# Reuse of the softmax probability buffer on the Pool engine in a semaphore-synchronised window-attention pipeline

A Trainium2 kernel in raw Bass, reviewed for correctness before it was run.

## The reference

~~~python
import numpy as np
import jax
import jax.numpy as jnp
def _softmax(x, axis=-1):
    return jax.nn.softmax(x, axis=axis)
def _gelu(x):
    return jax.nn.gelu(x, approximate=True)
def _silu(x):
    return jax.nn.silu(x)
def _sigmoid(x):
    return jax.nn.sigmoid(x)
def _layernorm(x, axis=-1, eps=1e-5):
    m = jnp.mean(x, axis=axis, keepdims=True)
    v = jnp.var(x, axis=axis, keepdims=True)
    return (x - m) / jnp.sqrt(v + eps)
def _scatter_add(tgt, idx, src, axis=0):
    return tgt.at[idx].add(src)
def _segment_sum(src, seg, n):
    return jax.ops.segment_sum(src, seg, n)
kernel_name = 'mk_conv_preact_d1_conv_nchw256_336103'
def setup_inputs(seed: int = 0):
    np.random.seed(seed)
    _w = jnp.asarray
    def _rec_inputs():
        import jax
        import jax.numpy as jnp
        _gk = jax.random.key(seed)
        x = -0.0002091 + 1 * jax.random.normal(jax.random.fold_in(_gk, 1), (32, 256, 56, 56), jnp.float32)
        return x
    x = _rec_inputs()
    def _L0_conv_setup():
        import jax, jax.numpy as jnp
        import numpy as np
        WS = 7
        HEADS = 4
        DH = 64
        SCALE = DH ** (-0.5)
        def _forward(x, qk_w, v_w):
            B, C, H, W = x.shape
            pad_b = (WS - H % WS) % WS
            pad_r = (WS - W % WS) % WS
            x = jnp.pad(x, ((0, 0), (0, 0), (0, pad_b), (0, pad_r)))
            Hp, Wp = (H + pad_b, W + pad_r)
            n1, n2 = (Hp // WS, Wp // WS)
            qk = jnp.einsum('bchw,oc->bohw', x, qk_w)
            v = jax.nn.relu(jnp.einsum('bchw,oc->bohw', x, v_w))
            def part_r(t):
                b, c = t.shape[:2]
                return t.reshape(b, c, WS, n1, WS, n2).transpose(0, 3, 5, 1, 2, 4).reshape(b * n1 * n2, c, WS, WS)
            def merge_r(t, b):
                c = t.shape[1]
                return t.reshape(b, n1, n2, c, WS, WS).transpose(0, 3, 4, 1, 5, 2).reshape(b, c, Hp, Wp)
            def part_c(t):
                b, c = t.shape[:2]
                return t.reshape(b, c, n1, WS, n2, WS).transpose(0, 2, 4, 1, 3, 5).reshape(b * n1 * n2, c, WS, WS)
            def merge_c(t, b):
                c = t.shape[1]
                return t.reshape(b, n1, n2, c, WS, WS).transpose(0, 3, 1, 4, 2, 5).reshape(b, c, Hp, Wp)
            def win_attn(qk_win, v_win):
                bw = qk_win.shape[0]
                N = WS * WS
                qkr = qk_win.reshape(bw, 2, HEADS, DH, N)
                q = qkr[:, 0].transpose(0, 1, 3, 2)
                k = qkr[:, 1].transpose(0, 1, 3, 2)
                dhv = v_win.shape[1] // HEADS
                vv = v_win.reshape(bw, HEADS, dhv, N).transpose(0, 1, 3, 2)
                attn = jax.nn.softmax(jnp.einsum('bhnd,bhmd->bhnm', q, k) * SCALE, axis=-1)
                o = jnp.einsum('bhnm,bhmd->bhnd', attn, vv)
                return o.transpose(0, 1, 3, 2).reshape(bw, HEADS * dhv, WS, WS)
            o_remote = merge_r(win_attn(part_r(qk), part_r(v)), B)
            o_close = merge_c(win_attn(part_c(qk), part_c(v)), B)
            out = o_remote + o_close
            return out[:, :, :H, :W]
        key = jax.random.key(seed)
        k1, k2, k3 = jax.random.split(key, 3)
        x = jax.random.normal(k1, (32, 256, 56, 56), dtype=jnp.float32)
        qk_w = jax.random.normal(k2, (512, 256), dtype=jnp.float32) * 0.02
        v_w = jax.random.normal(k3, (256, 256), dtype=jnp.float32) * 0.02
        return {'x': x, 'qk_w': qk_w, 'v_w': v_w}
    _L0_conv_all = _L0_conv_setup()
    _L0_conv_in = {k: v for k, v in _L0_conv_all.items() if k in ('qk_w', 'v_w', )}
    del _L0_conv_all
    return {
        "x": x,
        "L0_conv_qk_w": _L0_conv_in["qk_w"],
        "L0_conv_v_w": _L0_conv_in["v_w"],
    }
def reference(x, L0_conv_qk_w, L0_conv_v_w):
    import jax
    import jax.numpy as jnp
    def _L0_conv_ref(x, qk_w, v_w):
        import jax, jax.numpy as jnp
        import numpy as np
        WS = 7
        HEADS = 4
        DH = 64
        SCALE = DH ** (-0.5)
        def _forward(x, qk_w, v_w):
            B, C, H, W = x.shape
            pad_b = (WS - H % WS) % WS
            pad_r = (WS - W % WS) % WS
            x = jnp.pad(x, ((0, 0), (0, 0), (0, pad_b), (0, pad_r)))
            Hp, Wp = (H + pad_b, W + pad_r)
            n1, n2 = (Hp // WS, Wp // WS)
            qk = jnp.einsum('bchw,oc->bohw', x, qk_w)
            v = jax.nn.relu(jnp.einsum('bchw,oc->bohw', x, v_w))
            def part_r(t):
                b, c = t.shape[:2]
                return t.reshape(b, c, WS, n1, WS, n2).transpose(0, 3, 5, 1, 2, 4).reshape(b * n1 * n2, c, WS, WS)
            def merge_r(t, b):
                c = t.shape[1]
                return t.reshape(b, n1, n2, c, WS, WS).transpose(0, 3, 4, 1, 5, 2).reshape(b, c, Hp, Wp)
            def part_c(t):
                b, c = t.shape[:2]
                return t.reshape(b, c, n1, WS, n2, WS).transpose(0, 2, 4, 1, 3, 5).reshape(b * n1 * n2, c, WS, WS)
            def merge_c(t, b):
                c = t.shape[1]
                return t.reshape(b, n1, n2, c, WS, WS).transpose(0, 3, 1, 4, 2, 5).reshape(b, c, Hp, Wp)
            def win_attn(qk_win, v_win):
                bw = qk_win.shape[0]
                N = WS * WS
                qkr = qk_win.reshape(bw, 2, HEADS, DH, N)
                q = qkr[:, 0].transpose(0, 1, 3, 2)
                k = qkr[:, 1].transpose(0, 1, 3, 2)
                dhv = v_win.shape[1] // HEADS
                vv = v_win.reshape(bw, HEADS, dhv, N).transpose(0, 1, 3, 2)
                attn = jax.nn.softmax(jnp.einsum('bhnd,bhmd->bhnm', q, k) * SCALE, axis=-1)
                o = jnp.einsum('bhnm,bhmd->bhnd', attn, vv)
                return o.transpose(0, 1, 3, 2).reshape(bw, HEADS * dhv, WS, WS)
            o_remote = merge_r(win_attn(part_r(qk), part_r(v)), B)
            o_close = merge_c(win_attn(part_c(qk), part_c(v)), B)
            out = o_remote + o_close
            return out[:, :, :H, :W]
        return _forward(x, qk_w, v_w)
    def _gn(v, G=32, eps=1e-5):
        B_, C_, H_, W_ = v.shape
        g = v.reshape(B_, G, C_ // G, H_, W_)
        m = jnp.mean(g, axis=(2, 3, 4), keepdims=True)
        s = jnp.var(g, axis=(2, 3, 4), keepdims=True)
        return ((g - m) / jnp.sqrt(s + eps)).reshape(v.shape)
    def _ln_c(v, eps=1e-6):
        m = jnp.mean(v, axis=1, keepdims=True)
        s = jnp.var(v, axis=1, keepdims=True)
        return (v - m) / jnp.sqrt(s + eps)
    def _ln_t(v, eps=1e-5):
        m = jnp.mean(v, axis=-1, keepdims=True)
        s = jnp.var(v, axis=-1, keepdims=True)
        return (v - m) / jnp.sqrt(s + eps)
    def _to_tokens(v):
        B_, C_, H_, W_ = v.shape
        return v.reshape(B_, C_, H_ * W_).transpose(0, 2, 1)
    def _from_tokens(t, like):
        B_, C_, H_, W_ = like.shape
        return t.transpose(0, 2, 1).reshape(B_, C_, H_, W_)
    x = x + _L0_conv_ref(_gn(x), L0_conv_qk_w, L0_conv_v_w)
    return x
_drawn_inputs = setup_inputs
def setup_inputs(seed=0):
    import zlib
    import numpy as np
    out = dict(_drawn_inputs(seed))
    spreads = {}
    factors = {'L0_conv_qk_w': 8.0}
    for name, (base, spread) in spreads.items():
        noise = np.random.default_rng([zlib.crc32(name.encode()), seed]).standard_normal(out[name].shape)
        drawn = base * np.exp(spread * noise) if base else spread * noise
        out[name] = jnp.asarray(drawn.astype(out[name].dtype))
    for name, factor in factors.items():
        out[name] = (out[name] * factor).astype(out[name].dtype)
    return out
~~~

## The kernel before

This version failed with a data race:

~~~text
RaceCondition: Single-core race (core 0)
WRITE(probs) without proper synchronization with prior op READ(probs) which is Pool instruction #41, but this WRITE is only synchronized with Pool instructions through #39.
Prior Instruction I-11280 :  PL TensorTensor wait:S[s_phi]>=R[Pool_tmp_11277] out=[dt.float16@p_lo_set+1024:[[2048, 64], [128, 8], [1, 49]]] in=[dt.float32@probs_set+392:[[784, 64], [1, 392]], dt.float16@p_hi_set+1024:[[2048, 64], [128, 8], [1, 49]]] op=AluOpType.subtract  update:S[s_plo_a]++1
Current Instruction I-11299 :  PL TensorTensor wait:S[s_rsum]>=R[Pool_tmp_11296] out=[dt.float32@probs_set+392:[[784, 128], [1, 392]]] in=[dt.float32@exps_set+392:[[784, 128], [1, 392]], dt.float32@rsum_set+8:[[16, 128], [1, 8], [0, 49]]] op=AluOpType.mult  update:S[s_norm]++1
~~~

~~~python
import concourse.bass as bass
from concourse import mybir
from contextlib import ExitStack
F32 = mybir.dt.float32
F16 = mybir.dt.float16
ALU = mybir.AluOpType
ACT = mybir.ActivationFunctionType
AX = mybir.AxisListType.X
WS = 7
SIDE = 56
NW = SIDE // WS
PIX = SIDE * SIDE
TOK = WS * WS
SLOT = 64
P = 128
HEADS, DH = 4, 64
TILES = 2
GROUP = NW * TOK
STEPS = 32
ZEROS = 14
LAG_SCORES, LAG_MAX, LAG_SHIFT = 0, 0, 0
LAG_EXP, LAG_SUM, LAG_DIVIDE = 1, 1, 2
LAG_P = 3
LAG_V = 3
LAG_TURN, LAG_PT = 5, 5
LAG_MIX, LAG_OSB, LAG_ADD = 6, 5, 6
LAG_Q, LAG_K, LAG_KPARTS = -2, -2, -3
FIRST = -3
MOST = 6
AHEAD = 10
CH = 448
NCH = PIX // CH
W_TOP = 4.0
GN_EPS = 1e-5
SCALE = DH ** -0.5
def view(a, offset, dims):
    return bass.AP(a.tensor, a.offset + offset, [list(a.ap[0]), *[list(d) for d in dims]])
def window_attention(nc, x, qk_wt, v_wt, sel, grp, out):
    images = x.shape[0]
    x_d = x.rearrange("b (t p) h w -> b t p (h w)", p=P)
    out_d = out.rearrange("b (t p) h w -> b t p (h w)", p=P)
    ctx = ExitStack()
    with ctx:
        def sb(name, shape, dt):
            return ctx.enter_context(nc.sbuf_tensor(name, shape, dt))
        def pb(name, shape, dt=F32):
            return ctx.enter_context(nc.psum_tensor(name, shape, dt))
        def sem(name):
            return ctx.enter_context(nc.semaphore(name))
        img = sb("img", [P, 2, TILES, PIX], F32)
        xn_hi = sb("xn_hi", [P, 2, TILES, NW * NW * SLOT], F16)
        xn_lo = sb("xn_lo", [P, 2, TILES, NW * NW * SLOT], F16)
        q_hi = sb("q_hi", [P, 2, NW, P], F16)
        q_lo = sb("q_lo", [P, 2, NW, P], F16)
        k_hi = sb("k_hi", [P, 2, PIX], F16)
        k_lo = sb("k_lo", [P, 2, PIX], F16)
        w_f = sb("w_f", [P, TILES, 768], F32)
        w_hi = sb("w_hi", [P, TILES, 768], F16)
        w_lo = sb("w_lo", [P, TILES, 768], F16)
        select = sb("select", [P, TOK], F16)
        group_mean = sb("group_mean", [P, P], F32)
        smax = sb("smax", [P, 2, NW], F32)
        shifted = sb("shifted", [P, 2, GROUP], F32)
        exps = sb("exps", [P, 2, GROUP], F32)
        sums = sb("sums", [P, 2, NW], F32)
        rsum = sb("rsum", [P, 2, NW], F32)
        probs = sb("probs", [P, 2, GROUP], F32)
        p_hi = sb("p_hi", [P, 2, NW, P], F16)
        p_lo = sb("p_lo", [P, 2, NW, P], F16)
        pt = sb("pt", [P, 2, 2, GROUP], F16)
        v_hi = sb("v_hi", [P, 2, NW, P], F16)
        v_lo = sb("v_lo", [P, 2, NW, P], F16)
        o_sb = sb("o_sb", [P, 2, GROUP], F32)
        bn = sb("bn", [P, TILES, NCH, 6], F32)
        mv = sb("mv", [P, 2, TILES], F32)
        dev = sb("dev", [P, 3, TILES], F32)
        gstat = sb("gstat", [P, 2, TILES], F32)
        norm = sb("norm", [P, 2, TILES], F32)
        xt = sb("xt", [P, 2, GROUP], F32)
        ext = sb("ext", [P, 8], F32)
        ext_all = sb("ext_all", [P, 8], F32)
        amax = sb("amax", [P, 2], F32)
        inv_w = sb("inv_w", [P, 2], F32)
        rec_w = sb("rec_w", [P, 2], F32)
        mul_w = sb("mul_w", [P, 2], F32)
        sq_w = sb("sq_w", [P, 1], F32)
        exp_scale = sb("exp_scale", [P, 1], F32)
        v_scale = inv_w[:, 1:2]
        half = sb("half", [P, TILES], F32)
        ps_s = pb("ps_s", [P, 512])
        ps_q = pb("ps_q", [P, 512])
        ps_k = pb("ps_k", [P, 512])
        ps_v = [pb(f"ps_v{i}", [P, 512]) for i in range(2)]
        ps_t = pb("ps_t", [P, 2, 512])
        ps_o = pb("ps_o", [P, 512])
        ps_g = ps_k[:, 448:452]
        s_scores, s_max, s_shift, s_exp, s_sum, s_rsum, s_norm = map(
            sem, ("s_scores", "s_max", "s_shift", "s_exp", "s_sum", "s_rsum", "s_norm"))
        s_phi, s_plo_a, s_plo_b, s_turn, s_pt, s_v, s_vhi, s_vlo, s_mix, s_osb, s_add = map(
            sem, ("s_phi", "s_plo_a", "s_plo_b", "s_turn", "s_pt", "s_v", "s_vhi", "s_vlo", "s_mix", "s_osb", "s_add"))
        s_q, s_k, s_qhi, s_qlo, s_khi, s_klo = map(sem, ("s_q", "s_k", "s_qhi", "s_qlo", "s_khi", "s_klo"))
        s_bn, s_mv, s_mean, s_dev1, s_dev2, s_dev, s_var, s_gstat, s_rstd, s_nmean = map(
            sem, ("s_bn", "s_mv", "s_mean", "s_dev1", "s_dev2", "s_dev", "s_var", "s_gstat", "s_rstd", "s_nmean"))
        s_xt, s_xlo = map(sem, ("s_xt", "s_xlo"))
        s_xhi = [sem(f"s_xhi{i}") for i in range(2)]
        s_load = [sem(f"s_load{t}") for t in range(TILES)]
        s_store = [sem(f"s_store{t}") for t in range(TILES)]
        s_const, s_zero, s_zimg, s_half, s_ext, s_all, s_w, s_wprep = map(
            sem, ("s_const", "s_zero", "s_zimg", "s_half", "s_ext", "s_all", "s_w", "s_wprep"))
        block = ctx.enter_context(nc.Block())
        class At:
            def __init__(self, it):
                self.it = it
            def step(self, g):
                return self.it * (2 * STEPS) + (AHEAD + g + 1)
            def keys(self, g):
                return self.it * 32 + (16 * (g // STEPS) + g % STEPS + 1)
            def image(self, m, per=1):
                return self.it * (2 * per) + (m + 1) * per
            def chunk(self, m, n):
                return self.it * 64 + (32 * m + n + 1)
            def high(self, m, n):
                return self.it * 32 + (16 * m + n // 2 + 1)
        def place(g):
            s = g % STEPS
            return (g // STEPS) % 2, s // 16, (s // 2) % 8, s % 2
        def due(j, span):
            return span is None or span[0] <= j < span[1]
        def windows(a, dilated, r):
            if dilated:
                return view(a, SIDE * r, [[1, NW], [NW * SIDE, WS], [NW, WS]])
            return view(a, WS * SIDE * r, [[WS, NW], [SIDE, WS], [1, WS]])
        def tokens(a, dilated, r, w):
            if dilated:
                return view(a, SIDE * r + w, [[NW * SIDE, WS], [NW, WS]])
            return view(a, WS * SIDE * r + WS * w, [[SIDE, WS], [1, WS]])
        def slotted(a, first=0, pitch=SLOT):
            return view(a, first, [[pitch, NW], [1, TOK]])
        def by_window(a):
            return a.rearrange("p (w t) -> p w t", t=TOK)
        def by_row(a):
            return a.rearrange("p (w a b) -> p w a b", w=NW, b=WS)
        STATS = {10: [(0, 0), (0, 1), (0, 2)], 11: [(0, 3), (0, 4)], 12: [(0, 5), (0, 6)],
                 13: [(1, 0), (1, 1), (1, 2)], 14: [(1, 3), (1, 4)], 15: [(1, 5), (1, 6)]}
        AGGREGATE, MEAN, VARIANCE = 16, 17, 18
        FIRST_CHUNK, SPREAD = 19, 18.8
        ORDER = [(int(FIRST_CHUNK + SPREAD * n / 31), n // 16, n % 16 // 2, n % 2) for n in range(32)]
        assert all(step - LAG_V >= 16 * kind + 2 * r + 1 for step, kind, r, t in ORDER)
        assert ORDER[31][0] < STEPS + LAG_ADD
        BEFORE = sum(step < STEPS for step, *_ in ORDER)
        def chunk_of(dil, r):
            return 16 * dil + 2 * r + 1
        def chunks(g, odd, span):
            s = g % STEPS
            return [(g // STEPS + (step < STEPS), n, kind, r, t) for n, (step, kind, r, t) in enumerate(ORDER)
                    if step % STEPS == s and n % 2 == odd and due(g, span)]
        @block.sync
        def _(sp):
            def load(i, t, par):
                sp.dma_start(img[:, par, t, :], x_d[i, t]).then_inc(s_load[t], 16)
            def store(i, t, par):
                sp.dma_start(out_d[i, t], img[:, par, t, :]).then_inc(s_store[t], 16)
            for t in range(TILES):
                load(0, t, 0)
            sp.wait_ge(s_zimg, 1)
            sp.wait_ge(s_add, AHEAD)
            for t in range(TILES):
                load(1, t, 1)
            def image(at, m, nxt):
                sp.wait_ge(s_add, at.step(m * STEPS + STEPS - 1))
                for t in range(TILES):
                    store(at.it * 2 + m, t, m)
                if nxt is not None:
                    for t in range(TILES):
                        sp.wait_ge(s_store[t], at.it * 32 + 16 * (m + 1))
                        load(nxt, t, m)
            with sp.Fori(0, images // 2 - 1) as it:
                for m in range(2):
                    image(At(it), m, it * 2 + (m + 2))
            image(At(images // 2 - 1), 0, images - 1)
            image(At(images // 2 - 1), 1, None)
            for t in range(TILES):
                sp.wait_ge(s_store[t], 16 * images)
        @block.tensor
        def _(pe):
            mm = nc.tensor.matmul
            def three(o, stat, mov, first, last):
                mm(o, stat[0], mov[0], start=first, stop=False)
                mm(o, stat[0], mov[1], start=False, stop=False)
                return mm(o, stat[1], mov[0], start=False, stop=last)
            def project(bank, dil, r, hp, col):
                for c in range(TILES):
                    w = slice(col + P * hp, col + P * hp + P)
                    mov = [slotted(a[:, dil, c, :], r * NW * SLOT) for a in (xn_hi, xn_lo)]
                    last = three(bank[:, 0:GROUP], (w_hi[:, c, w], w_lo[:, c, w]), mov, c == 0, c == TILES - 1)
                return last
            def project_q(at, g):
                m, dil, r, hp = place(g)
                if dil:
                    pe.wait_ge(s_xlo, at.chunk(g // STEPS, chunk_of(dil, r)))
                pe.wait_ge(s_qlo, at.step(g - 1))
                project(ps_q, dil, r, hp, 0).then_inc(s_q, 1)
            def project_k(at, g, wait=True):
                m, dil, r, hp = place(g)
                if hp == 0:
                    pe.wait_ge(s_xlo, at.chunk(g // STEPS, chunk_of(dil, r)))
                if wait:
                    pe.wait_ge(s_klo, at.keys(g) - 1)
                project(ps_k, dil, r, hp, 256).then_inc(s_k, 1)
            def mean(at, m):
                pe.wait_ge(s_mv, at.image(m))
                mm(ps_g[:, 0:2], group_mean[:], mv[:, 0, :], start=True, stop=True).then_inc(s_mean, 1)
            def variance(at, m):
                pe.wait_ge(s_dev, at.image(m))
                mm(ps_g[:, 2:4], group_mean[:], dev[:, 2, :], start=True, stop=True).then_inc(s_var, 1)
            def scores(at, g):
                m, dil, r, hp = place(g)
                pe.wait_ge(s_qlo, at.step(g))
                if not dil:
                    pe.wait_ge(s_klo, at.keys(g))
                pe.wait_ge(s_shift, at.step(g - 1))
                for w in range(NW):
                    f = three(ps_s[:, w * TOK:w * TOK + TOK], (q_hi[:, g % 2, w, :], q_lo[:, g % 2, w, :]),
                              [tokens(a[:, hp, :], dil, r, w) for a in (k_hi, k_lo)], True, True)
                f.then_inc(s_scores, 1)
            def turn(at, g):
                pe.wait_ge(s_plo_a, at.step(g))
                pe.wait_ge(s_plo_b, at.step(g))
                pe.wait_ge(s_pt, at.step(g - 1))
                for k, part in enumerate((p_hi, p_lo)):
                    for w in range(NW):
                        f = mm(ps_t[:, k, w * TOK:w * TOK + TOK], part[:, g % 2, w, :], select[:],
                               start=True, stop=True)
                f.then_inc(s_turn, 1)
            def values(at, g):
                m, dil, r, hp = place(g)
                pe.wait_ge(s_vlo, at.step(g - 2))
                cols = slice(512 + P * hp, 512 + P * hp + P)
                for w in range(0, NW, 2):
                    for c in range(TILES):
                        at_w = slice((r * NW + w) * SLOT, (r * NW + w + 2) * SLOT)
                        f = three(ps_v[g % 2][:, w * DH:w * DH + P], [a[:, dil, c, at_w] for a in (xn_hi, xn_lo)],
                                  (w_hi[:, c, cols], w_lo[:, c, cols]), c == 0, c == TILES - 1)
                f.then_inc(s_v, 1)
            def mix(at, g):
                pe.wait_ge(s_osb, at.step(g - 1))
                pe.wait_ge(s_pt, at.step(g))
                pe.wait_ge(s_vlo, at.step(g))
                for w in range(NW):
                    t = slice(w * TOK, w * TOK + TOK)
                    f = three(ps_o[:, t], (v_hi[:, g % 2, w, :], v_lo[:, g % 2, w, :]),
                              (pt[:, g % 2, 0, t], pt[:, g % 2, 1, t]), True, True)
                f.then_inc(s_mix, 1)
            def step(at, g, span=None):
                if due(g - LAG_K, span) and not place(g - LAG_K)[1]:
                    project_k(at, g - LAG_K, g >= 0 or g > LAG_K)
                if due(g - LAG_MIX, span):
                    mix(at, g - LAG_MIX)
                if due(g - LAG_TURN, span):
                    turn(at, g - LAG_TURN)
                if g % STEPS == MEAN and due(g, span):
                    mean(at, g // STEPS + 1)
                if g % STEPS == VARIANCE and due(g, span):
                    variance(at, g // STEPS + 1)
                if due(g - LAG_V, span):
                    values(at, g - LAG_V)
                if due(g - LAG_SCORES, span):
                    scores(at, g - LAG_SCORES)
                if due(g - LAG_Q, span):
                    project_q(at, g - LAG_Q)
            zero = At(0)
            pe.wait_ge(s_const, 32)
            mean(zero, 0)
            variance(zero, 0)
            pe.wait_ge(s_wprep, 3)
            pe.wait_ge(s_zero, ZEROS)
            for g in range(FIRST, 0):
                step(zero, g, (0, STEPS))
            pe.wait_ge(s_xlo, BEFORE)
            with pe.Fori(0, images // 2) as it:
                for g in range(2 * STEPS):
                    step(At(it), g)
            for g in range(2 * STEPS, 2 * STEPS + MOST):
                step(At(images // 2 - 1), g, (0, 2 * STEPS))
        @block.scalar
        def _(act):
            def copy(o, i):
                return nc.scalar.activation(o, i, ACT.Copy)
            def q_part(at, g):
                act.wait_ge(s_q, at.step(g))
                for h in range(2):
                    o = slice(64 * h, 64 * h + 64)
                    f = copy(slotted(q_hi[o, g % 2, 0, :], 64 * h, P), by_window(ps_q[o, 0:GROUP]))
                f.then_inc(s_qhi, 1)
            def k_part(at, g):
                m, dil, r, hp = place(g)
                act.wait_ge(s_k, at.keys(g))
                copy(windows(k_hi[:, hp, :], dil, r), by_row(ps_k[:, 0:GROUP])).then_inc(s_khi, 1)
            def x_part(at, m, n, kind, r, t):
                act.wait_ge(s_xt, at.chunk(m, n))
                copy(slotted(xn_hi[:, kind, t, :], r * NW * SLOT), by_window(xt[:, n % 2, :])).then_inc(s_xhi[0], 1)
            def p_part(at, g):
                act.wait_ge(s_norm, at.step(g))
                for h in range(2):
                    o = slice(64 * h, 64 * h + 64)
                    f = copy(slotted(p_hi[o, g % 2, 0, :], 64 * h, P), by_window(probs[o, g % 2, :]))
                f.then_inc(s_phi, 1)
            def turned(at, g):
                act.wait_ge(s_turn, at.step(g))
                copy(pt[:, g % 2, :, :], ps_t[:, :, 0:GROUP]).then_inc(s_pt, 1)
            def exp(at, g):
                act.wait_ge(s_shift, at.step(g))
                nc.scalar.activation(exps[:, g % 2, :], shifted[:, g % 2, :], ACT.Exp,
                                     scale=exp_scale[:, 0:1]).then_inc(s_exp, 1)
            def mixed(at, g):
                act.wait_ge(s_mix, at.step(g))
                act.wait_ge(s_add, at.step(g - 2))
                nc.scalar.activation(o_sb[:, g % 2, :], ps_o[:, 0:GROUP], ACT.Copy,
                                     scale=v_scale).then_inc(s_osb, 1)
            def v_part(at, g):
                act.wait_ge(s_v, at.step(g))
                for odd in range(2):
                    for h in range(2):
                        src = ps_v[g % 2][64 * odd:64 * odd + 64, :].rearrange("p (j n) -> p j n", n=P)
                        f = nc.scalar.activation(v_hi[64 * h:64 * h + 64, g % 2, odd::2, DH * h:DH * h + DH],
                                                 src[:, :, DH * h:DH * h + DH], ACT.Relu)
                f.then_inc(s_vhi, 1)
            def step(at, g, span=None):
                if due(g - LAG_PT, span):
                    turned(at, g - LAG_PT)
                if due(g - LAG_P, span):
                    p_part(at, g - LAG_P)
                if due(g - LAG_EXP, span):
                    exp(at, g - LAG_EXP)
                if due(g - LAG_Q, span):
                    q_part(at, g - LAG_Q)
                if due(g - LAG_KPARTS, span) and not place(g - LAG_KPARTS)[1]:
                    k_part(at, g - LAG_KPARTS)
                if due(g - LAG_OSB, span):
                    mixed(at, g - LAG_OSB)
                if due(g - LAG_V, span):
                    v_part(at, g - LAG_V)
                for chunk in chunks(g, 0, span):
                    x_part(at, *chunk)
            act.dma_start(w_f[:, :, 0:512], qk_wt.rearrange("(t p) n -> p t n", p=P)).then_inc(s_w, 16)
            act.dma_start(w_f[:, :, 512:768], v_wt.rearrange("(t p) n -> p t n", p=P)).then_inc(s_w, 16)
            act.dma_start(select[:], sel).then_inc(s_const, 16)
            act.dma_start(group_mean[:], grp).then_inc(s_const, 16)
            zero = At(0)
            act.wait_ge(s_zero, ZEROS)
            for n, (_, kind, r, t) in enumerate(ORDER[:BEFORE]):
                if n % 2 == 0:
                    x_part(zero, 0, n, kind, r, t)
            for g in range(FIRST, 0):
                step(zero, g, (0, STEPS))
            act.wait_ge(s_wprep, 3)
            with act.Fori(0, images // 2) as it:
                for g in range(2 * STEPS):
                    step(At(it), g)
            for g in range(2 * STEPS, 2 * STEPS + MOST):
                step(At(images // 2 - 1), g, (0, 2 * STEPS))
        @block.vector
        def _(dve):
            V = nc.vector
            def q_part(at, g):
                dve.wait_ge(s_qhi, at.step(g))
                for h in range(2):
                    o = slice(64 * h, 64 * h + 64)
                    f = V.tensor_tensor(slotted(q_lo[o, g % 2, 0, :], 64 * h, P), by_window(ps_q[o, 0:GROUP]),
                                        slotted(q_hi[o, g % 2, 0, :], 64 * h, P), ALU.subtract)
                f.then_inc(s_qlo, 1)
            def k_part(at, g):
                m, dil, r, hp = place(g)
                dve.wait_ge(s_khi, at.keys(g))
                V.tensor_tensor(windows(k_lo[:, hp, :], dil, r), by_row(ps_k[:, 0:GROUP]),
                                windows(k_hi[:, hp, :], dil, r), ALU.subtract).then_inc(s_klo, 1)
            def stats(at, m, t, c):
                if c == 0:
                    dve.wait_ge(s_load[t], at.image(m, 16))
                V.bn_stats(bn[:, t, c, :], img[:, m % 2, t, c * CH:c * CH + CH]).then_inc(s_bn, 1)
            def aggregate(at, m):
                for t in range(TILES):
                    f = V.bn_aggr(mv[:, :, t], bn[:, t, :, :])
                f.then_inc(s_mv, 1)
            def deviation(at, m):
                dve.wait_ge(s_mean, at.image(m))
                V.tensor_tensor(dev[:, 0, :], ps_g[:, 0:2], mv[:, 0, :], ALU.subtract)
                V.tensor_scalar(gstat[:, 0, :], ps_g[:, 0:2], -1.0, None, ALU.mult).then_inc(s_dev1, 1)
                dve.wait_ge(s_dev1, at.image(m))
                V.tensor_tensor(dev[:, 1, :], dev[:, 0, :], dev[:, 0, :], ALU.mult).then_inc(s_dev2, 1)
                dve.wait_ge(s_dev2, at.image(m))
                V.tensor_tensor(dev[:, 2, :], dev[:, 1, :], mv[:, 1, :], ALU.add).then_inc(s_dev, 1)
            def group_variance(at, m):
                dve.wait_ge(s_var, at.image(m))
                V.tensor_scalar(gstat[:, 1, :], ps_g[:, 2:4], GN_EPS, None, ALU.add).then_inc(s_gstat, 1)
            def largest(at, g):
                dve.wait_ge(s_scores, at.step(g))
                V.tensor_reduce(smax[:, g % 2, :], by_window(ps_s[:, 0:GROUP]), axis=AX, op=ALU.max).then_inc(s_max, 1)
            def shift(at, g):
                dve.wait_ge(s_max, at.step(g))
                V.tensor_tensor(by_window(shifted[:, g % 2, :]), by_window(ps_s[:, 0:GROUP]),
                                smax[:, g % 2, :].unsqueeze(2).to_broadcast([P, NW, TOK]),
                                ALU.subtract).then_inc(s_shift, 1)
            def total(at, g):
                dve.wait_ge(s_exp, at.step(g))
                V.tensor_reduce(sums[:, g % 2, :], by_window(exps[:, g % 2, :]), axis=AX, op=ALU.add).then_inc(s_sum, 1)
            def inverse(at, g):
                dve.wait_ge(s_sum, at.step(g))
                V.reciprocal(rsum[:, g % 2, :], sums[:, g % 2, :]).then_inc(s_rsum, 1)
            def p_part(at, g):
                o = slice(64, P)
                dve.wait_ge(s_phi, at.step(g))
                V.tensor_tensor(slotted(p_lo[o, g % 2, 0, :], 64, P), by_window(probs[o, g % 2, :]),
                                slotted(p_hi[o, g % 2, 0, :], 64, P), ALU.subtract).then_inc(s_plo_b, 1)
            def normed(at, m, n, kind, r, t, first=False):
                if n == 0:
                    dve.wait_ge(s_nmean, at.image(m))
                if not first or n >= 2:
                    dve.wait_ge(s_xlo, at.chunk(m, n - 2))
                V.tensor_scalar(by_row(xt[:, n % 2, :]), windows(img[:, m % 2, t, :], kind, r), norm[:, 0, t:t + 1],
                                norm[:, 1, t:t + 1], ALU.mult, ALU.add).then_inc(s_xt, 1)
            def x_part(at, m, n, kind, r, t):
                dve.wait_ge(s_xt, at.chunk(m, n))
                V.tensor_copy(slotted(xn_hi[:, kind, t, :], r * NW * SLOT), by_window(xt[:, n % 2, :])).then_inc(s_xhi[1], 1)
            def v_part(at, g):
                dve.wait_ge(s_vhi, at.step(g))
                for odd in range(2):
                    for h in range(2):
                        src = ps_v[g % 2][64 * odd:64 * odd + 64, :].rearrange("p (j n) -> p j n", n=P)
                        at_h = (slice(64 * h, 64 * h + 64), g % 2, slice(odd, NW, 2), slice(DH * h, DH * h + DH))
                        f = V.scalar_tensor_tensor(v_lo[at_h], src[:, :, DH * h:DH * h + DH], 0.0, v_hi[at_h],
                                                   ALU.max, ALU.subtract)
                f.then_inc(s_vlo, 1)
            def step(at, g, span=None):
                if g % STEPS == AGGREGATE and due(g, span):
                    dve.wait_ge(s_bn, at.image(g // STEPS + 1, TILES * NCH))
                if due(g - LAG_MAX, span):
                    largest(at, g - LAG_MAX)
                if due(g - LAG_SUM, span):
                    total(at, g - LAG_SUM)
                if due(g - LAG_SHIFT, span):
                    shift(at, g - LAG_SHIFT)
                if due(g, span):
                    for t, c in STATS.get(g % STEPS, ()):
                        stats(at, g // STEPS + 1, t, c)
                    if g % STEPS == AGGREGATE:
                        aggregate(at, g // STEPS + 1)
                for chunk in chunks(g, 0, span):
                    normed(at, *chunk)
                if due(g - LAG_Q, span):
                    q_part(at, g - LAG_Q)
                if due(g - LAG_P, span):
                    p_part(at, g - LAG_P)
                if due(g - LAG_SUM, span):
                    inverse(at, g - LAG_SUM)
                if due(g - LAG_KPARTS, span) and not place(g - LAG_KPARTS)[1]:
                    k_part(at, g - LAG_KPARTS)
                if due(g, span):
                    if g % STEPS == MEAN:
                        deviation(at, g // STEPS + 1)
                    if g % STEPS == VARIANCE:
                        group_variance(at, g // STEPS + 1)
                for chunk in chunks(g, 1, span):
                    normed(at, *chunk)
                if due(g - LAG_V, span):
                    v_part(at, g - LAG_V)
                for chunk in chunks(g, 1, span):
                    x_part(at, *chunk)
            def zeros(a):
                V.memset(a, 0.0).then_inc(s_zero, 1)
            V.memset(img[:, 1, :, :], 0.0).then_inc(s_zimg, 1)
            zeros(xn_hi[:, :, :, :].bitcast(F32))
            zeros(q_hi[:, :, :].bitcast(F32))
            zeros(p_hi[:, :, :, :].bitcast(F32))
            zeros(pt[:, :, :, :].bitcast(F32))
            zeros(shifted[:, :, :])
            zeros(rsum[:, :, :])
            zeros(o_sb[:, :, :])
            zero = At(0)
            for t in range(TILES):
                for c in range(NCH):
                    stats(zero, 0, t, c)
            dve.wait_ge(s_bn, TILES * NCH)
            aggregate(zero, 0)
            deviation(zero, 0)
            group_variance(zero, 0)
            dve.wait_ge(s_w, 32)
            for n, (cols, op) in enumerate((((0, 512), ALU.max), ((0, 512), ALU.min), ((512, 768), ALU.max), ((512, 768), ALU.min))):
                V.tensor_reduce(ext[:, 2 * n:2 * n + 2], w_f[:, :, cols[0]:cols[1]], axis=AX, op=op).then_inc(s_ext, 1)
            dve.wait_ge(s_all, 1)
            V.tensor_reduce(amax[:], ext_all[:].rearrange("p (a b) -> p a b", b=4), axis=AX, op=ALU.max).then_inc(s_ext, 1)
            dve.wait_ge(s_ext, 5)
            V.tensor_scalar(inv_w[:], amax[:], 1e-30, 1.0 / W_TOP, ALU.max, ALU.mult).then_inc(s_ext, 1)
            dve.wait_ge(s_ext, 6)
            V.reciprocal(mul_w[:], inv_w[:]).then_inc(s_ext, 1)
            V.tensor_tensor(sq_w[:], inv_w[:, 0:1], inv_w[:, 0:1], ALU.mult).then_inc(s_ext, 1)
            dve.wait_ge(s_ext, 8)
            V.tensor_scalar(exp_scale[:], sq_w[:], SCALE, None, ALU.mult).then_inc(s_wprep, 1)
            for n, cols in enumerate(((0, 512), (512, 768))):
                V.tensor_scalar(w_f[:, :, cols[0]:cols[1]], w_f[:, :, cols[0]:cols[1]], mul_w[:, n:n + 1], None,
                                ALU.mult).then_inc(s_ext, 1)
            dve.wait_ge(s_ext, 10)
            V.tensor_copy(w_hi[:], w_f[:]).then_inc(s_wprep, 1)
            dve.wait_ge(s_wprep, 2)
            V.tensor_tensor(w_lo[:], w_f[:], w_hi[:], ALU.subtract).then_inc(s_wprep, 1)
            dve.wait_ge(s_zero, ZEROS)
            for n, (_, kind, r, t) in enumerate(ORDER[:BEFORE]):
                normed(zero, 0, n, kind, r, t, True)
                if n % 2:
                    x_part(zero, 0, n, kind, r, t)
            for g in range(FIRST, 0):
                step(zero, g, (0, STEPS))
            with dve.Fori(0, images // 2) as it:
                for g in range(2 * STEPS):
                    step(At(it), g)
            for g in range(2 * STEPS, 2 * STEPS + MOST):
                step(At(images // 2 - 1), g, (0, 2 * STEPS))
        @block.gpsimd
        def _(pool):
            G = nc.gpsimd
            def scale_of(at, m):
                pool.wait_ge(s_gstat, at.image(m))
                G.tensor_tensor(out=norm[:, 0, :], in0=gstat[:, 1, :], in1=half[:], op=ALU.pow).then_inc(s_rstd, 1)
                pool.wait_ge(s_rstd, at.image(m))
                G.tensor_tensor(out=norm[:, 1, :], in0=gstat[:, 0, :], in1=norm[:, 0, :],
                                op=ALU.mult).then_inc(s_nmean, 1)
            def low(at, m, n, kind, r, t):
                pool.wait_ge(s_xhi[n % 2], at.high(m, n))
                G.tensor_tensor(out=slotted(xn_lo[:, kind, t, :], r * NW * SLOT), in0=by_window(xt[:, n % 2, :]),
                                in1=slotted(xn_hi[:, kind, t, :], r * NW * SLOT), op=ALU.subtract).then_inc(s_xlo, 1)
            def add(at, g):
                m, dil, r, hp = place(g)
                pool.wait_ge(s_osb, at.step(g))
                pool.wait_ge(s_add, at.step(g - 1))
                acc = windows(img[:, m, hp, :], dil, r)
                G.tensor_tensor(out=acc, in0=by_row(o_sb[:, g % 2, :]), in1=acc, op=ALU.add).then_inc(s_add, 1)
            def divide(at, g):
                pool.wait_ge(s_rsum, at.step(g))
                G.tensor_tensor(out=by_window(probs[:, g % 2, :]), in0=by_window(exps[:, g % 2, :]),
                                in1=rsum[:, g % 2, :].unsqueeze(2).to_broadcast([P, NW, TOK]),
                                op=ALU.mult).then_inc(s_norm, 1)
            def p_part(at, g):
                o = slice(0, 64)
                pool.wait_ge(s_phi, at.step(g))
                G.tensor_tensor(out=slotted(p_lo[o, g % 2, 0, :], 0, P), in0=by_window(probs[o, g % 2, :]),
                                in1=slotted(p_hi[o, g % 2, 0, :], 0, P), op=ALU.subtract).then_inc(s_plo_a, 1)
            def step(at, g, span=None):
                if due(g - LAG_DIVIDE, span):
                    divide(at, g - LAG_DIVIDE)
                if due(g - LAG_P, span):
                    p_part(at, g - LAG_P)
                for chunk in chunks(g, 0, span):
                    low(at, *chunk)
                if due(g - LAG_ADD, span):
                    add(at, g - LAG_ADD)
                for chunk in chunks(g, 1, span):
                    low(at, *chunk)
                if g % STEPS == VARIANCE and due(g, span):
                    scale_of(at, g // STEPS + 1)
            G.memset(half[:], -0.5).then_inc(s_half, 1)
            G.memset(xn_lo[:, :, :, :].bitcast(F32), 0.0).then_inc(s_zero, 1)
            G.memset(q_lo[:, :, :].bitcast(F32), 0.0).then_inc(s_zero, 1)
            G.memset(p_lo[:, :, :, :].bitcast(F32), 0.0).then_inc(s_zero, 1)
            G.memset(v_hi[:, :, :, :].bitcast(F32), 0.0).then_inc(s_zero, 1)
            G.memset(v_lo[:, :, :, :].bitcast(F32), 0.0).then_inc(s_zero, 1)
            G.memset(probs[:, :, :], 0.0).then_inc(s_zero, 1)
            G.memset(exps[:, :, :], 1.0).then_inc(s_zero, 1)
            for lag, stages in ((LAG_SCORES, (s_q, s_qhi, s_qlo, s_scores, s_max, s_shift)),
                                (LAG_EXP, (s_exp, s_sum, s_rsum)), (LAG_DIVIDE, (s_norm,)),
                                (LAG_P, (s_phi, s_plo_a, s_plo_b)), (LAG_V, (s_v, s_vhi, s_vlo)), (LAG_TURN, (s_turn, s_pt)),
                                (LAG_MIX, (s_mix, s_add)), (LAG_OSB, (s_osb,))):
                for s in stages:
                    pool.sem_inc(s, AHEAD - lag)
            pool.wait_ge(s_half, 1)
            pool.wait_ge(s_ext, 4)
            G.partition_all_reduce(ext_all[:], ext[:], P, bass.bass_isa.ReduceOp.absmax).then_inc(s_all, 1)
            zero = At(0)
            scale_of(zero, 0)
            for n, (_, kind, r, t) in enumerate(ORDER[:BEFORE]):
                low(zero, 0, n, kind, r, t)
            with pool.Fori(0, images // 2) as it:
                for g in range(2 * STEPS):
                    step(At(it), g)
            for g in range(2 * STEPS, 2 * STEPS + MOST):
                step(At(images // 2 - 1), g, (0, 2 * STEPS))
def kernel(x, L0_conv_qk_w, L0_conv_v_w):
    import numpy as np
    import concourse.bacc as bacc
    from concourse.bass_utils import run_bass_kernel_spmd
    sel = np.zeros((P, TOK), np.float16)
    for h in range(2):
        for a in range(WS):
            for b in range(WS):
                sel[SLOT * h + WS * a + b, WS * a + b] = 1
    grp = np.kron(np.eye(P // 8), np.full((8, 8), 0.125)).astype(np.float32)
    nc = bacc.Bacc("TRN2", target_bir_lowering=False, num_devices=1)
    arrays = {
        "x_dram": np.ascontiguousarray(x),
        "qk_wt_dram": np.ascontiguousarray(np.asarray(L0_conv_qk_w).T),
        "v_wt_dram": np.ascontiguousarray(np.asarray(L0_conv_v_w).T),
        "sel_dram": sel,
        "grp_dram": grp,
    }
    args = [nc.dram_tensor(n, a.shape, mybir.dt.from_np(a.dtype), kind="ExternalInput").ap()
            for n, a in arrays.items()]
    out = nc.dram_tensor("out_dram", arrays["x_dram"].shape, F32, kind="ExternalOutput").ap()
    window_attention(nc, *args, out)
    r = run_bass_kernel_spmd(nc, [arrays], core_ids=[0])
    return r.results[0]["out_dram"]
~~~

## The change

The kernel group-normalises each image, forms Q, K and V in split fp16, runs contiguous and dilated window attention, and adds the result to the image, with five engines pipelined by semaphores. `probs` has two slots, so `divide(g)` overwrites the slot that `p_part(g - 2)` read. The edit makes Pool wait on `s_plo_a` for step `g - 2` before that write, so the low-half subtraction has finished reading.

~~~diff
--- before.py
+++ after.py
@@ -535,8 +535,9 @@
                 acc = windows(img[:, m, hp, :], dil, r)
                 G.tensor_tensor(out=acc, in0=by_row(o_sb[:, g % 2, :]), in1=acc, op=ALU.add).then_inc(s_add, 1)
             def divide(at, g):
                 pool.wait_ge(s_rsum, at.step(g))
+                pool.wait_ge(s_plo_a, at.step(g - 2))
                 G.tensor_tensor(out=by_window(probs[:, g % 2, :]), in0=by_window(exps[:, g % 2, :]),
                                 in1=rsum[:, g % 2, :].unsqueeze(2).to_broadcast([P, NW, TOK]),
                                 op=ALU.mult).then_inc(s_norm, 1)
             def p_part(at, g):
~~~

## The check

The check is the build for the chip, then a run in the instruction-level simulator with its race detector on. The run must end, and the outputs must be finite and agree with the reference within bounds. The ways it can end:

A. it passes
B. a data race: two accesses to the same memory (SBUF, PSUM or DRAM) that nothing orders, a PSUM bank conflict among them
C. a semaphore race: a wait that different increments can meet, or an increment or clear that is not ordered with a wait and can change what the wait sees
D. deadlock or hang: instructions wait on each other for ever, whether the build finds the cycle, the simulator stops, or the run times out
E. NaN or inf turns up in an output or on the way
F. wrong values: finite, but they differ from the reference by more than the check allows
G. a read of memory that was never written or still holds another tile's data, or an access out of bounds
H. the build refuses the kernel: no space, an operand or instruction that the hardware rules do not allow, or a check of the builder such as low-precision accumulation
I. the chip stops the program with an error

## The review, before the run

**The changed wait.** `divide(d)` runs at Pool step d+2 and `p_part(d-2)` at step d+1, so the awaited increment is earlier in Pool's own order and cannot deadlock.
- Counts: `s_plo_a` starts at `AHEAD - LAG_P` = 7. `divide(-2)` needs 7. `divide(-1)` needs 8, which `p_part(-3)` supplies. Each trip adds 64 to both sides, and the epilogue keeps the order.
- Other readers of the slot: ACT is covered by Pool's earlier `s_phi` wait. DVE is covered because its `p_part(d-2)` precedes `inverse(d)`, which posts `s_rsum`.

The reported race is closed.

**Checked and safe.**
- `exps`, `sums`, `rsum`: ACT waits `s_norm(d-2)` in `p_part` before `exp(d)`, and the later stages inherit that.
- `shifted`, `smax`, `ps_s`: ordered by `s_exp(d-1)` and `s_shift(d-1)`.
- `p_hi`, `p_lo`: `turned(d-2)` precedes ACT `p_part(d)`.
- `pt`, `ps_t`, `ps_o`, `o_sb`, `v_hi`, `v_lo`, `ps_v`: each has a wait on its last reader.
- `k_hi` across images: `k_part(32)` writes rows 0–6 while scores 30 and 31 read rows 7, 15, …, 55.
- `ps_g` shares the `ps_k` bank, but steps 17 and 18 lie outside the key steps.
- `s_zero` reaches 7 + 7 = 14. The extra final load brings `s_load` to the 528 that the last dummy statistics need.
- Prologue steps run on zeroed buffers, with `exps` = 1, so no NaN arises.

**Least trusted: `xt` and the counters `s_xt` and `s_xlo`.** The waits assume chunks go in order of n. `step` issues all even chunks before odd ones: `for chunk in chunks(g, 0, span): normed(at, *chunk)`, later `chunks(g, 1, span)`. With `FIRST_CHUNK, SPREAD = 19, 18.8`, the chunk steps are:

| n | 22 | 23 | 24 | 25 | 26 | 27 | 28 | 29 |
|---|---|---|---|---|---|---|---|---|
| step | 32 | 32 | 33 | 34 | 34 | 35 | 35 | 36 |

Steps 34 and 35 each pair an odd n with the next even n, so the even one goes first. The unrolled prologue issues n = 0–21 in order. The inversion first appears at loop g = 2.

*Loop g = 2, DVE.* `s_xt` stands at 25. `normed(26)` makes it 26, then `normed(25)` makes it 27. `x_part(25)` executes `dve.wait_ge(s_xt, at.chunk(m, n))`, which is 26. `normed(26)` meets that, so nothing orders the read of `xt[:, 1, :]` after `normed(25)` wrote it. The `v_part` between them waits only on `s_vhi(-1)`, which does not depend on `normed(25)`. The Trainium skill's VectorE page ("VectorE: DVE Perf Modes") says the pipeline drain does not make a same-engine read-after-write safe. The earlier report shows that the detector does not credit program order within an engine, at least on Pool.

*Loop g = 4, DVE against Pool.* `low` is inverted the same way.
- The increments of `s_xlo` are: `low(26)` 26, `low(25)` 27, `low(28)` 28, `low(27)` 29.
- `normed(29)` waits `at.chunk(m, n - 2)` = 28, which `low(28)` meets.
- It then overwrites `xt[:, 1, :]` while `low(27)` may still be reading it.
- No other chain covers this. DVE's `p_part(1)` leads back only to `divide(1)`, which comes before `low(27)` in Pool's order.

This second race crosses engines, so leniency about DVE's own order would not hide it. The earlier failure struck at Pool g = 1, so neither place had yet been reached.

Step 35's `normed(27)` escapes: `normed(28)` has already waited for 27, which includes `low(25)`.

**Numerics.** The split-fp16 products and max-shifted softmax look sound. In-order DVE timing would probably still give right values at g = 2, so the detector should speak before any value comparison does.

Chances: A 8%, B 84%, C 3%, D 2%, E 1%, F 1%, G 0.5%, H 0.3%, I 0.2%.

Forecast: B.

## The result

The version failed with a data race.

~~~text
RaceCondition: Single-core race (core 0)
READ(xt) without proper synchronization with prior op WRITE(xt) which is DVE instruction #120, but this READ is only synchronized with DVE instructions through #114.
Prior Instruction I-9555 : DVE TensorScalarPtr wait:S[s_xlo]>=R[DVE_tmp_9495] out=[dt.float32@xt_set+392:[[784, 128], [1, 392]]] in=[dt.float32@img_set+3360:[[12544, 128], [1, 8], [448, 7], [8, 7]], dt.float32@norm_set+1:[[4, 128], [1, 1]], dt.float32@norm_set+3:[[4, 128], [1, 1]]] op0=AluOpType.mult reverse0=False op1=AluOpType.add reverse1=False apply_transpose=False is_tensor_scalar_addr=False is_scalar_tensor_tensor=False is_tensor_tensor_scan=False negate_second_output=False  update:S[s_xt]++1
Current Instruction I-9564 : DVE TensorCopy wait:S[s_xt]>=R[DVE_tmp_9561] out=[dt.float16@xn_hi_set+14336:[[16384, 128], [64, 8], [1, 49]]] in=[dt.float32@xt_set+392:[[784, 128], [1, 392]]]  update:S[s_xhi1]++1
~~~

## The repair

A later version passed the same check. Against the failing version:

~~~diff
--- before.py
+++ after.py
@@ -24,7 +24,7 @@
 LAG_V = 3
 LAG_TURN, LAG_PT = 5, 5
 LAG_MIX, LAG_OSB, LAG_ADD = 6, 5, 6
-LAG_Q, LAG_K, LAG_KPARTS = -2, -2, -3
+LAG_Q, LAG_K = -2, -3
 FIRST = -3
 MOST = 6
 AHEAD = 10
@@ -101,8 +101,7 @@
         s_q, s_k, s_qhi, s_qlo, s_khi, s_klo = map(sem, ("s_q", "s_k", "s_qhi", "s_qlo", "s_khi", "s_klo"))
         s_bn, s_mv, s_mean, s_dev1, s_dev2, s_dev, s_var, s_gstat, s_rstd, s_nmean = map(
             sem, ("s_bn", "s_mv", "s_mean", "s_dev1", "s_dev2", "s_dev", "s_var", "s_gstat", "s_rstd", "s_nmean"))
-        s_xt, s_xlo = map(sem, ("s_xt", "s_xlo"))
-        s_xhi = [sem(f"s_xhi{i}") for i in range(2)]
+        s_xt, s_xhi, s_xlo = map(sem, ("s_xt", "s_xhi", "s_xlo"))
         s_load = [sem(f"s_load{t}") for t in range(TILES)]
         s_store = [sem(f"s_store{t}") for t in range(TILES)]
         s_const, s_zero, s_zimg, s_half, s_ext, s_all, s_w, s_wprep = map(
@@ -119,8 +118,6 @@
                 return self.it * (2 * per) + (m + 1) * per
             def chunk(self, m, n):
                 return self.it * 64 + (32 * m + n + 1)
-            def high(self, m, n):
-                return self.it * 32 + (16 * m + n // 2 + 1)
         def place(g):
             s = g % STEPS
             return (g // STEPS) % 2, s // 16, (s // 2) % 8, s % 2
@@ -150,10 +147,11 @@
         BEFORE = sum(step < STEPS for step, *_ in ORDER)
         def chunk_of(dil, r):
             return 16 * dil + 2 * r + 1
-        def chunks(g, odd, span):
+        def chunks(g, first, span):
             s = g % STEPS
-            return [(g // STEPS + (step < STEPS), n, kind, r, t) for n, (step, kind, r, t) in enumerate(ORDER)
-                    if step % STEPS == s and n % 2 == odd and due(g, span)]
+            found = [(g // STEPS + (step < STEPS), n, kind, r, t) for n, (step, kind, r, t) in enumerate(ORDER)
+                     if step % STEPS == s and due(g, span)]
+            return found[:1] if first else found[1:]
         @block.sync
         def _(sp):
             def load(i, t, par):
@@ -252,8 +250,6 @@
                               (pt[:, g % 2, 0, t], pt[:, g % 2, 1, t]), True, True)
                 f.then_inc(s_mix, 1)
             def step(at, g, span=None):
-                if due(g - LAG_K, span) and not place(g - LAG_K)[1]:
-                    project_k(at, g - LAG_K, g >= 0 or g > LAG_K)
                 if due(g - LAG_MIX, span):
                     mix(at, g - LAG_MIX)
                 if due(g - LAG_TURN, span):
@@ -268,6 +264,8 @@
                     scores(at, g - LAG_SCORES)
                 if due(g - LAG_Q, span):
                     project_q(at, g - LAG_Q)
+                if due(g - LAG_K, span) and not place(g - LAG_K)[1]:
+                    project_k(at, g - LAG_K, g > LAG_K)
             zero = At(0)
             pe.wait_ge(s_const, 32)
             mean(zero, 0)
@@ -298,7 +296,7 @@
                 copy(windows(k_hi[:, hp, :], dil, r), by_row(ps_k[:, 0:GROUP])).then_inc(s_khi, 1)
             def x_part(at, m, n, kind, r, t):
                 act.wait_ge(s_xt, at.chunk(m, n))
-                copy(slotted(xn_hi[:, kind, t, :], r * NW * SLOT), by_window(xt[:, n % 2, :])).then_inc(s_xhi[0], 1)
+                copy(slotted(xn_hi[:, kind, t, :], r * NW * SLOT), by_window(xt[:, n % 2, :])).then_inc(s_xhi, 1)
             def p_part(at, g):
                 act.wait_ge(s_norm, at.step(g))
                 for h in range(2):
@@ -334,14 +332,15 @@
                     exp(at, g - LAG_EXP)
                 if due(g - LAG_Q, span):
                     q_part(at, g - LAG_Q)
-                if due(g - LAG_KPARTS, span) and not place(g - LAG_KPARTS)[1]:
-                    k_part(at, g - LAG_KPARTS)
+                if due(g - LAG_K, span) and not place(g - LAG_K)[1]:
+                    k_part(at, g - LAG_K)
                 if due(g - LAG_OSB, span):
                     mixed(at, g - LAG_OSB)
                 if due(g - LAG_V, span):
                     v_part(at, g - LAG_V)
-                for chunk in chunks(g, 0, span):
-                    x_part(at, *chunk)
+                for first in (True, False):
+                    for chunk in chunks(g, first, span):
+                        x_part(at, *chunk)
             act.dma_start(w_f[:, :, 0:512], qk_wt.rearrange("(t p) n -> p t n", p=P)).then_inc(s_w, 16)
             act.dma_start(w_f[:, :, 512:768], v_wt.rearrange("(t p) n -> p t n", p=P)).then_inc(s_w, 16)
             act.dma_start(select[:], sel).then_inc(s_const, 16)
@@ -349,8 +348,7 @@
             zero = At(0)
             act.wait_ge(s_zero, ZEROS)
             for n, (_, kind, r, t) in enumerate(ORDER[:BEFORE]):
-                if n % 2 == 0:
-                    x_part(zero, 0, n, kind, r, t)
+                x_part(zero, 0, n, kind, r, t)
             for g in range(FIRST, 0):
                 step(zero, g, (0, STEPS))
             act.wait_ge(s_wprep, 3)
@@ -419,9 +417,6 @@
                     dve.wait_ge(s_xlo, at.chunk(m, n - 2))
                 V.tensor_scalar(by_row(xt[:, n % 2, :]), windows(img[:, m % 2, t, :], kind, r), norm[:, 0, t:t + 1],
                                 norm[:, 1, t:t + 1], ALU.mult, ALU.add).then_inc(s_xt, 1)
-            def x_part(at, m, n, kind, r, t):
-                dve.wait_ge(s_xt, at.chunk(m, n))
-                V.tensor_copy(slotted(xn_hi[:, kind, t, :], r * NW * SLOT), by_window(xt[:, n % 2, :])).then_inc(s_xhi[1], 1)
             def v_part(at, g):
                 dve.wait_ge(s_vhi, at.step(g))
                 for odd in range(2):
@@ -445,7 +440,7 @@
                         stats(at, g // STEPS + 1, t, c)
                     if g % STEPS == AGGREGATE:
                         aggregate(at, g // STEPS + 1)
-                for chunk in chunks(g, 0, span):
+                for chunk in chunks(g, True, span):
                     normed(at, *chunk)
                 if due(g - LAG_Q, span):
                     q_part(at, g - LAG_Q)
@@ -453,19 +448,17 @@
                     p_part(at, g - LAG_P)
                 if due(g - LAG_SUM, span):
                     inverse(at, g - LAG_SUM)
-                if due(g - LAG_KPARTS, span) and not place(g - LAG_KPARTS)[1]:
-                    k_part(at, g - LAG_KPARTS)
+                if due(g - LAG_K, span) and not place(g - LAG_K)[1]:
+                    k_part(at, g - LAG_K)
                 if due(g, span):
                     if g % STEPS == MEAN:
                         deviation(at, g // STEPS + 1)
                     if g % STEPS == VARIANCE:
                         group_variance(at, g // STEPS + 1)
-                for chunk in chunks(g, 1, span):
+                for chunk in chunks(g, False, span):
                     normed(at, *chunk)
                 if due(g - LAG_V, span):
                     v_part(at, g - LAG_V)
-                for chunk in chunks(g, 1, span):
-                    x_part(at, *chunk)
             def zeros(a):
                 V.memset(a, 0.0).then_inc(s_zero, 1)
             V.memset(img[:, 1, :, :], 0.0).then_inc(s_zimg, 1)
@@ -506,8 +499,6 @@
             dve.wait_ge(s_zero, ZEROS)
             for n, (_, kind, r, t) in enumerate(ORDER[:BEFORE]):
                 normed(zero, 0, n, kind, r, t, True)
-                if n % 2:
-                    x_part(zero, 0, n, kind, r, t)
             for g in range(FIRST, 0):
                 step(zero, g, (0, STEPS))
             with dve.Fori(0, images // 2) as it:
@@ -525,7 +516,7 @@
                 G.tensor_tensor(out=norm[:, 1, :], in0=gstat[:, 0, :], in1=norm[:, 0, :],
                                 op=ALU.mult).then_inc(s_nmean, 1)
             def low(at, m, n, kind, r, t):
-                pool.wait_ge(s_xhi[n % 2], at.high(m, n))
+                pool.wait_ge(s_xhi, at.chunk(m, n))
                 G.tensor_tensor(out=slotted(xn_lo[:, kind, t, :], r * NW * SLOT), in0=by_window(xt[:, n % 2, :]),
                                 in1=slotted(xn_hi[:, kind, t, :], r * NW * SLOT), op=ALU.subtract).then_inc(s_xlo, 1)
             def add(at, g):
@@ -550,11 +541,11 @@
                     divide(at, g - LAG_DIVIDE)
                 if due(g - LAG_P, span):
                     p_part(at, g - LAG_P)
-                for chunk in chunks(g, 0, span):
+                for chunk in chunks(g, True, span):
                     low(at, *chunk)
                 if due(g - LAG_ADD, span):
                     add(at, g - LAG_ADD)
-                for chunk in chunks(g, 1, span):
+                for chunk in chunks(g, False, span):
                     low(at, *chunk)
                 if g % STEPS == VARIANCE and due(g, span):
                     scale_of(at, g // STEPS + 1)
~~~

## Which parts matter

Each of these was run through the same check:

- only the part of the repair at lines 153 to 271 (from `def chunks(g, odd, span):`) of the failing version: failed with a data race ("RaceCondition: Single-core race (core 0) / WRITE(xn_hi) without proper synchronization with prior op READ(xn_hi) which is PE instruction #5, but this WRITE is only synchronized with PE instructions through #2. / Prior Instruction I-155 :  PE Matmult out=[dt.float32@ps_q_set:[[512, 128], [1, 392]]] in=[dt.float16@xn_hi_set:[[16384, 128], [64, 8], [1, 49]], dt.float16@w_lo_set:[[1536, 128], [1, 128]]] start_tensor_calc=False stop_tensor_calc=False tile_size=(128, 128) tile_position=(0, 0) ")
- only the part of the repair at lines 456 to 468 (from `if due(g - LAG_KPARTS, span) and not place(g - LAG_KPARTS)[1]:`) of the failing version: failed with a data race ("RaceCondition: Single-core race (core 0) / WRITE(xt) without proper synchronization with prior op WRITE(xt) which is DVE instruction #85, but this WRITE is only synchronized with DVE instructions through #83. / Prior Instruction I-9466 : DVE TensorScalarPtr wait:S[s_xlo]>=R[DVE_tmp_9463] out=[dt.float32@xt_set:[[784, 128], [1, 392]]] in=[dt.float32@img_set+168:[[12544, 128], [1, 8], [448, 7], [8, 7]], dt.float32@norm_set:[[4, 128], [1, 1]], dt.float32@norm_set+2:[[4, 128], [1, 1]]] op0=AluOpType.mult reverse0=False op1=AluOpType.add reverse1=False apply_")
- the repair without its part at lines 153 to 271 (from `def chunks(g, odd, span):`) of the failing version: failed with a data race ("RaceCondition: Single-core race (core 0) / WRITE(xt) without proper synchronization with prior op READ(xt) which is Pool instruction #44, but this WRITE is only synchronized with Pool instructions through #42. / Prior Instruction I-11316 :  PL TensorTensor wait:S[s_xhi]>=R[Pool_tmp_11313] out=[dt.float16@xn_lo_set+9728:[[16384, 128], [64, 8], [1, 49]]] in=[dt.float32@xt_set:[[784, 128], [1, 392]], dt.float16@xn_hi_set+9728:[[16384, 128], [64, 8], [1, 49]]] op=AluOpType.subtract  update:S[s_xlo]++1")
- the repair without its part at lines 352 to 448 (from `if n % 2 == 0:`) of the failing version: deadlocked ("DeadlockException: Deadlock detected! / simulate(): machine quiescent with 65 timeline(s) still parked — deadlock: /   core 0 I-11187: parked on SemWait { wait: SyncWait { sync_type: semaphore, id: 135, ant_name: Some("s_xhi"), wait_mode: sem_ge_imm, wait_value: Some(3), wait_reg: None }, receive_overhead_ns: 35 }")

## Why

`s_xt` and `s_xlo` are read as positions: `at.chunk(m, n)` for the first image is n + 1, so the waits rely on increments arriving in order of n. `chunks`, which the change did not touch, broke that order. Its filter `n % 2 == odd` makes every step handle even chunks first, then odd ones. With `FIRST_CHUNK, SPREAD = 19, 18.8`, step 34 holds n = 25 and n = 26, so 26 goes first.

The prologue issues n = 0–21 in order. On the first trip, g = 0 adds 22 and 23, and g = 1 adds 24, so `s_xt` is 25. At g = 2, `normed(26)` makes it 26 and `normed(25)` makes it 27. `x_part(25)` waits `at.chunk(m, n)` = 26, which `normed(26)` already gave.

The message fits exactly. `img_set+3360` is 3136 + 4·56 with dilated strides, hence t = 1, r = 4, n = 25. `xn_hi_set+14336` is the same chunk. After `normed(26)` DVE issues two instructions of `q_part`, then `p_part`, `inverse`, `k_part` and `normed(25)`. If `normed(25)` is #120, `normed(26)` is #114, the limit the tool names.

The cure is chunk order: `return found[:1] if first else found[1:]`, with `normed` and `low` calling `chunks` with True then False and `x_part` looping over both. Each engine then takes chunks by rising n, so the counts mean what the waits assume. This is real ordering, not a silenced check.

The repair without lines 153 to 271 supports this. There the old parity filter receives True first, so odd goes before even. At g = 0 `low(23)` raises `s_xlo` to 23 and `low(22)` raises it to 24. `normed(24)` waits for 23 and may overwrite slot 0 under `low(22)`. The message names chunk 22 (`xn_lo_set+9728`) as Pool #44, synchronised through #42. Pool issues `low(23)`, `add`, `low(22)`, which matches. Moving every `x_part` to ACT and merging `s_xhi` therefore does not cure it by itself.

The other cut runs show how the edits depend on one another.

- Lines 153 to 271 alone also move `project_k` behind `project_q` while `LAG_K` is still -2. `project_q(0)` then precedes the only `s_xlo` wait that had covered it. PE #3 to #5 are its first three matmuls after `mean` and `variance`, and #5 is the reader reported. This run says nothing about chunk order.
- Lines 456 to 468 alone call the old filter with 0 and then False, so chunk 22 is normalised twice (`img_set+168`: r = 3, t = 0). That is the write-write race.
- Without lines 352 to 448, ACT's prologue copies only even chunks and DVE copies none. Pool passes `low(0)` and `low(1)`, then `low(2)` waits for `s_xhi` ≥ 3. ACT has done `x_part(0)` and `x_part(2)`; its next, `x_part(4)`, needs `s_xt` ≥ 5 from `normed(4)`. DVE's `normed(4)` needs `s_xlo` ≥ 3 from `low(2)`, which closes the cycle.

`LAG_K = -3`, dropping `LAG_KPARTS` and moving `project_k` form a separate schedule change, unrelated to `xt`.

No run shows the ordered `chunks` with odd copies left on DVE. By the code that would also put the `s_xt` and `s_xlo` counts in order if the `x_part` loops still chose by parity; not run. So the evidence does not settle whether the move to ACT was needed.

## On a chip

For the reported pair, probably no harm: the Trainium skill's VectorE page says a same-engine read-after-write can be stale without a semaphore but that one intervening DVE instruction removed this, and `v_part` issues four between. The same misordering lets DVE's `normed(29)` overwrite `xt` while Pool's `low(27)` may still read it, and by the code no other wait orders those two accesses, so wrong values are possible there. No chip run is shown.

## The review in hindsight

The review was right in letter and cause. The deciding step was tabulating `int(FIRST_CHUNK + SPREAD * n / 31)` and finding an odd chunk paired with the next even one in step 34, then counting `s_xt`: 25, then 26 from `normed(26)`, against a wait of 26 in `x_part(25)`. The message names that chunk, that slot and that last synchronised instruction.

Its second prediction, `normed(29)` over `low(27)`, was not reached. The repair without lines 153 to 271 shows the same mechanism between `normed(24)` and `low(22)`.

One omission: it cited the VectorE page for same-engine staleness at g = 2 without adding that one intervening instruction removed the effect in that measurement, although it had itself noted the `v_part` in between. That affects the chip question, not the forecast.

## What to carry to other kernels

When a wait takes a count to mean "item n is done", list the increments in the order the code issues them and compare with n; a filter by parity or class inside a step can swap neighbours that a straight prologue keeps in order. Check every semaphore along the chain, since here the same swap broke both `s_xt` and `s_xlo`. In these runs the detector asked for a semaphore order even between two DVE instructions, and in the earlier report between two Pool instructions. When an ordering helper changes its meaning, change all its callers together: here two partial repairs that passed new arguments to the old filter raced on `xt`.
